# A change to a kernel

A Trainium2 kernel in raw Bass. Each change is traced through the code before it is run; then its result is given, and at the end why.

## The inputs

From the reference program:

~~~python
kernel_name = 'mk_sandwich_d1_jaxref_r4_b61a87'
_drawn_inputs = setup_inputs
def setup_inputs(seed: int=0):
    np.random.seed(seed)
    _w = jnp.asarray
    def _L0_attn_setup():
        import jax, jax.numpy as jnp
        import numpy as np
        N_IN = 256
        KSIZE = 31
        PAD_L = 30
        HEADS = 16
        key = jax.random.key(seed)
        k1, k2 = jax.random.split(key)
        B, T, C = (2, 512, N_IN)
        x = jax.random.normal(k1, (B, T, C), dtype=jnp.float32)
        w_lin = jax.random.normal(k2, (HEADS * KSIZE, C), dtype=jnp.float32) * (1.0 / np.sqrt(C))
        return {'x': x, 'w_lin': w_lin}
    _L0_attn_in = _L0_attn_setup()
    def _L0_ffn_setup():
        import jax, jax.numpy as jnp
        import numpy as np
        HIDDEN = 256
        MOE_FF = 128
        SHARED_FF = 704
        NUM_EXPERTS = 16
        TOP_K = 2
        NORM_TOPK = True
        key = jax.random.key(seed)
        ks = jax.random.split(key, 8)
        s = 0.02
        return {'layer_input': jax.random.normal(ks[0], (1, 512, HIDDEN), dtype=jnp.float32), 'gate_w': jax.random.normal(ks[1], (NUM_EXPERTS, HIDDEN), dtype=jnp.float32) * s, 'w_gate_up': jax.random.normal(ks[2], (NUM_EXPERTS, HIDDEN, 2 * MOE_FF), dtype=jnp.float32) * s, 'w_down': jax.random.normal(ks[3], (NUM_EXPERTS, MOE_FF, HIDDEN), dtype=jnp.float32) * s, 'shared_w_gate': jax.random.normal(ks[4], (SHARED_FF, HIDDEN), dtype=jnp.float32) * s, 'shared_w_up': jax.random.normal(ks[5], (SHARED_FF, HIDDEN), dtype=jnp.float32) * s, 'shared_w_down': jax.random.normal(ks[6], (HIDDEN, SHARED_FF), dtype=jnp.float32) * s, 'shared_gate_w': jax.random.normal(ks[7], (1, HIDDEN), dtype=jnp.float32) * s}
    _L0_ffn_in = _L0_ffn_setup()
    _d = {'L0_attn_x': _L0_attn_in['x'], 'L0_attn_w_lin': _L0_attn_in['w_lin'], 'L0_ffn_gate_w': _L0_ffn_in['gate_w'], 'L0_ffn_w_gate_up': _L0_ffn_in['w_gate_up'], 'L0_ffn_w_down': _L0_ffn_in['w_down'], 'L0_ffn_shared_w_gate': _L0_ffn_in['shared_w_gate'], 'L0_ffn_shared_w_up': _L0_ffn_in['shared_w_up'], 'L0_ffn_shared_w_down': _L0_ffn_in['shared_w_down'], 'L0_ffn_shared_gate_w': _L0_ffn_in['shared_gate_w']}
    _x0 = _d['L0_attn_x']
    _d['L0_attn_x'] = jax.random.normal(jax.random.fold_in(jax.random.key(seed), 1), (4, 2048, 256), dtype=_x0.dtype)
    del _x0
    return _d
def setup_inputs(seed=0):
    import zlib
    import numpy as np
    out = dict(_drawn_inputs(seed))
    spreads = {}
    factors = {}
    for name, (base, spread) in spreads.items():
        noise = np.random.default_rng([zlib.crc32(name.encode()), seed]).standard_normal(out[name].shape)
        drawn = base * np.exp(spread * noise) if base else spread * noise
        out[name] = jnp.asarray(drawn.astype(out[name].dtype))
    for name, factor in factors.items():
        out[name] = (out[name] * factor).astype(out[name].dtype)
    return out
~~~

## The kernel

This version passes the check below. Parts that the changes do not touch are left out, as marked.

~~~python
from contextlib import ExitStack
import concourse.bass as bass
from concourse import mybir
F32 = mybir.dt.float32
F32R = mybir.dt.float32r
BF16 = mybir.dt.bfloat16
U32 = mybir.dt.uint32
I32 = mybir.dt.int32
ALU = mybir.AluOpType
ACT = mybir.ActivationFunctionType
AX = mybir.AxisListType
P = 128
BATCH, SEQ, C = 4, 2048, 256
T = BATCH * SEQ
HEADS, KS, HC = 16, 31, 16
CC = C // P
J = 32
HALVES = 2
NB = T // J // HALVES
NBB = SEQ // J
HS, NG = 4, 4
SLOT_C = C // HS
MW = SLOT_C + HS
CB = 8
NCH = NB // CB
NT = T // P
FF, E, MF = 704, 16, 128
FT = 6
FL = FF - (FT - 1) * P
GW = 18
TOPK = 2
NBLK = T * TOPK // P + E - 1
SLOTS = (NBLK + 1) * P
NBK = NBLK + 1
# ... lines 35 to 38 left out
def build_program(nc, x, xp, wd, gw, wsh, wdn, we, out):
    first_d = nc.dram_tensor("first_stores", [8, P, 4], F32).ap()
    xn_d = nc.dram_tensor("xn_scratch", [BATCH, NBB + 1, J, C], F32).ap()
    yn_d = nc.dram_tensor("yn_scratch", [NT, P, C], F32).ap()
    ynt_d = nc.dram_tensor("ynt_scratch", [NT, P, CC, P], F32).ap()
    x2_d = nc.dram_tensor("x2_scratch", [NT, P, C], F32).ap()
    sh_d = nc.dram_tensor("shared_scratch", [4 * FIRST, P, C], F32).ap()
    yg_d = nc.dram_tensor("expert_rows", [SLOTS, C], F32).ap()
    with ExitStack() as ctx:
        def sb(name, shape, dt=F32):
            return ctx.enter_context(nc.sbuf_tensor(name, shape, dt))
        ident = sb("ident", [P, P])
        ones = sb("ones", [P, P])
        neg_half = sb("neg_half", [P, 4])
        eps = sb("eps", [P, 4])
        logits = sb("logits", [P, NT, GW])
        slots = sb("slots", [P, NT, TOPK], U32)
        share = sb("share", [P, NT, TOPK])
        shgate = sb("shgate", [P, NT])
        ids = sb("ids", [P, NBK], U32)
        block_expert = sb("block_expert", [1, NBK + 12], I32)
        pb = [ctx.enter_context(nc.psum_tensor(f"bank{i}", [P, 512], F32)) for i in range(8)]
        top = TopTwo(nc, logits, sb, ctx.enter_context(nc.semaphore("top_step")))
        low = Area(ctx, nc, "low_parts", 4 * (CC * 2 * FF + FT * C))
        split = [sb("gh", [P, CC, 2 * FF], F32R), low.put("gl", [P, CC, 2 * FF], F32R, 0),
                 sb("dh", [P, FT, C], F32R), low.put("dl", [P, FT, C], F32R, 4 * CC * 2 * FF)]
        raw = low.put("graw", [P, CC, 2 * FF], F32, 0), low.put("draw", [P, FT, C], F32, 4 * CC * 2 * FF)
        sems = {n: ctx.enter_context(nc.semaphore("sh_" + n)) for n in Shared.SEMS}
# ... lines 67 to 86 stand in the diff
        ctx.enter_context(nc.sbuf_tensor(name, [P, size // 4 + 8], F32))
    def put(self, name, shape, dt, at):
        return self.nc.alloc_sbuf_tensor_at(name, shape, dt, offset=self.start + at)
class TopTwo:
    EARLY = NT - 8
    def __init__(self, nc, logits, sb, s_step):
        self.nc, self.logits, self.s_step, self.steps = nc, logits, s_step, 0
        self.iota = sb("iota_i", [P, E], I32)
        self.rev = sb("rev", [P, E])
        self.best = sb("best", [P, TOPK, NT])
        self.which = sb("which", [P, TOPK, NT])
# ... lines 98 to 104 left out
    def find(self, ve, lo, hi, pick, rest):
        v, n = self.nc.vector, hi - lo
        lg = self.logits[:, lo:hi, 0:E]
        rv = self.rev[:, None, :].to_broadcast([P, n, E])
        for k in range(TOPK):
            src = lg if k == 0 else rest[:]
            best, which = self.best[:, k, lo:hi], self.which[:, k, lo:hi]
            self.done(ve, v.tensor_reduce(best, src, AX.X, ALU.max))
            self.done(ve, v.tensor_tensor(pick[:], src, self.over_experts(best, n), ALU.is_equal))
            self.done(ve, v.tensor_tensor(pick[:], pick[:], rv, ALU.mult))
            self.done(ve, v.tensor_reduce(which, pick[:], AX.X, ALU.max))
            if k == 0:
                self.done(ve, v.tensor_tensor(pick[:], rv, self.over_experts(which, n), ALU.is_equal))
                self.done(ve, v.scalar_tensor_tensor(rest[:], pick[:], -3e38, lg, ALU.mult, ALU.add))
def skewed(eng, count, *work):
    lead, lag = max(0, *(o for o, _ in work)), max(0, *(-o for o, _ in work))
    def step(i, q):
# ... lines 122 to 125 left out
    turns = (count - lead - lag) // U
    for i in range(-lead, lag):
        step(i, i % 2)
    with eng.Fori(0, turns) as k:
        for u in range(U):
# ... lines 131 to 137 stand in the diff
    with ExitStack() as ctx:
        def sb(name, shape, dt=F32):
            return ctx.enter_context(nc.sbuf_tensor(name, shape, dt))
        def sem(name):
            return ctx.enter_context(nc.semaphore(name))
# ... lines 143 to 150 left out
        st = sb("st", [P, 2, 2, 6])
        mv = sb("mv", [P, 2, 2, 2])
# ... lines 153 to 185 left out
        block = ctx.enter_context(nc.Block())
# ... lines 187 to 212 left out
        def _(sp):
# ... lines 214 to 248 left out
            def taps_step(h, i):
                at(h, i + 4, load_x)
                at(h, i + 2, store_xn)
                if h == 0 and i == 0:
                    sp.dma_start(gws[:], gw).then_inc(s["gw_in"], 16)
                    sp.wait_ge(s["zeros"], 1)
                    for a in range(BATCH):
                        sp.dma_start(xn_d[a, 0], zero[0:J, 0:C]).then_inc(s["padded"], 16)
            def product_step(h, i):
                at(h, i + 2, load_xs)
                at(h, i, load_xr)
# ... lines 260 to 266 stand in the diff
                    for n in range(2):
                        load_turned(sp, sems, turned[0], ynt_d, n)
            flow(taps_step, product_step)
            for q in range(2):
                for name in ("x2_out", "yn_out", "ynt_out"):
                    sp.wait_ge(s[f"{name}{q}"], HALVES * NCH * 8 - (32 if name == "ynt_out" else 0))
        @block.gpsimd
        def _(po):
# ... lines 275 to 352 left out
        def _(ve):
# ... lines 354 to 426 left out
            def taps_step(h, i):
# ... lines 428 to 430 left out
                if h == 0 and i == -2:
                    for c in range(CC):
                        ve.wait_ge(s["w_hi"], c + 1)
                        nc.vector.tensor_tensor(wl[:, c], wraw[:, c], wh[:, c].bitcast(F32), ALU.subtract).then_inc(s["w_lo"], 1)
            def product_step(h, i):
# ... lines 436 to 442 stand in the diff
            ve.wait_ge(s["lg_ok"], top.EARLY + 2)
            top.find(ve, 0, top.EARLY, pick, rest)
        @block.scalar
        def _(act):
            for c in range(CC):
                act.dma_start(wraw[:, c], wd[:, c]).then_inc(s[f"w_in{c}"], 16)
# ... lines 449 to 509 left out
            def taps_step(h, i):
# ... lines 511 to 518 left out
                if h == 0 and 0 <= i < 4:
                    part = slice(i % 2 * FF, i % 2 * FF + FF)
# ... lines 521 to 525 left out
                if h == 0 and 8 <= i < 12:
                    part = slice(i % 2 * FF, i % 2 * FF + FF)
                    nc.scalar.activation(gh[:, i // 2 - 4, part], graw[:, i // 2 - 4, part], ACT.Copy).then_inc(s["g_hi"], 1)
                if h == 0 and 12 <= i < 15:
                    nc.scalar.activation(dh[:, 2 * i - 24:2 * i - 22], draw[:, 2 * i - 24:2 * i - 22], ACT.Copy
                                         ).then_inc(s["g_hi"], 1)
            def product_step(h, i):
                at(h, i - 6, put_logits)
# ... lines 534 to 540 stand in the diff
        def _(pe):
            for name, credit in (("psl_full", 4), ("pse_full", 4), ("pso_full", 2)):
                pe.sem_inc(s[name], credit)
            pe.wait_ge(s["ident_ok"], 1)
            def turn_x(n):
                if n == NPR:
                    pe.wait_ge(s["av_ok"], (NCH - 1) * 2 + 4)
                for u in range(2):
# ... lines 549 to 551 left out
                    for c in range(CC):
                        ins = nc.tensor.transpose(psx[u][:, c * P:(c + 1) * P], xn[:, n % 2, u, c * P:(c + 1) * P], ident[:])
# ... lines 554 to 594 left out
            def turn_yn(n):
                for t in range(2):
# ... lines 597 to 599 left out
                    for c in range(CC):
                        ins = nc.tensor.transpose(psy[t][:, c * P:(c + 1) * P], yn[:, n % 2, t, c * P:(c + 1) * P], ident[:])
                    ins.then_inc(s["psy_full"], 1)
            def router(n):
# ... lines 604 to 606 left out
                for t in range(2):
                    for c in range(CC):
                        ins = nc.tensor.matmul(psy[t][:, 0:GW], ynt[:, n % 2, t, c], gws[:, c, :],
                                               start=(c == 0), stop=(c == CC - 1))
                    ins.then_inc(s["psg_full"], 1)
            def taps_step(h, i):
                at(h, i - 2, turn_e)
                at(h, i + 1, turn_x)
                at(h, i, taps)
            def product_step(h, i):
                at(h, i - 6, router)
# ... lines 618 to 640 stand in the diff
    @staticmethod
    def result(n, t):
        bank = 4 if n < FIRST else 4 + 2 * (n % 2)
        return bank + t // 2, slice(t % 2 * C, t % 2 * C + C)
    def split_high(self, act, n):
        split_high(self.nc, act, self.s, self.yt, self.yh, n)
    def silu(self, act, n, m):
        f, k = self.size(m), m % 2
        act.wait_ge(self.s["gu_full"], n * FT + m + 1)
        self.nc.scalar.activation(self.sg[0:f, k], self.pb[2 * k][0:f, :], ACT.Silu).then_inc(self.s["sg_ok"], 1)
# ... lines 651 to 654 left out
    def leave(self, act, n, to):
        act.wait_ge(self.s["dn_full"], n + 1)
        for t in range(4):
            o, done = to(t)
            bank, part = self.result(n, t)
            self.nc.scalar.activation(o, self.pb[bank][:, None, part], ACT.Copy,
                                      scale=self.shgate[:, n * 4 + t:n * 4 + t + 1]).then_inc(done, 1)
    def split_low(self, ve, n):
        split_low(self.nc, ve, self.s, self.yt, self.yh, self.yl, n)
    def gated(self, ve, n, m):
        f, k = self.size(m), m % 2
        ve.wait_ge(self.s["sg_ok"], n * FT + m + 1)
        up = self.pb[2 * k + 1][:] if m < FT - 1 else self.pb[2 * k][FL:2 * FL, :]
        self.nc.vector.tensor_tensor(self.hf[0:f, k], self.sg[0:f, k], up, ALU.mult).then_inc(self.s["hf_ok"], 1)
    def inner_low(self, ve, n, m):
        f, k, g = self.size(m), m % 2, (m + FT * n) % 4
        ve.wait_ge(self.s["hh_ok"], n * FT + m + 1)
# ... lines 672 to 684 stand in the diff
                for w, y in ((self.gh, self.yh), (self.gh, self.yl), (self.gl, self.yh)):
# ... lines 686 to 692 stand in the diff
        terms = ((self.hh, self.dh), (self.hh, self.dl), (self.hl, self.dh))
        if m == FT - 1:
            terms = terms[0:2]
        for t in range(4):
            bank, part = self.result(n, t)
            o = self.pb[bank][:, part]
            for j, (a, w) in enumerate(terms):
                ins = self.nc.tensor.matmul(o, a[:, g, t * P:(t + 1) * P], w[:, m, :],
                                            start=(m == 0 and t % 2 == 0 and j == 0), stop=(m == FT - 1 and j == 1),
                                            skip_group_check=True)
# ... lines 703 to 710 stand in the diff
                    self.gate_up(pe, n, m + 2)
                elif n + 1 < hi:
                    self.gate_up(pe, n + 1, m + 2 - FT)
                between(n, m)
                self.down(pe, n, m)
def split_high(nc, act, sems, yt, yh, n):
    act.wait_ge(sems[f"yt_in{n % 2}"], n // 2 * 16 + 16)
    nc.scalar.activation(yh[:, n % 2].rearrange("p c (t n) -> p t c n", t=4), yt[:, n % 2], ACT.Copy).then_inc(sems["yh_ok"], 1)
def split_low(nc, ve, sems, yt, yh, yl, n):
    ve.wait_ge(sems["yh_ok"], n + 1)
    nc.vector.tensor_tensor(yl[:, n % 2].rearrange("p c (t n) -> p t c n", t=4), yt[:, n % 2],
                            yh[:, n % 2].bitcast(F32).rearrange("p c (t n) -> p t c n", t=4),
                            ALU.subtract).then_inc(sems["yl_ok"], 1)
def load_turned(eng, sems, yt, ynt_d, n):
    if n > 1:
        eng.wait_ge(sems["yl_ok"], n - 1)
    eng.dma_start(yt[:, n % 2], ynt_d[n * 4:n * 4 + 4].rearrange("t p c n -> p t c n")).then_inc(sems[f"yt_in{n % 2}"], 16)
def gather_rows(nc, to, yn_d, ids, b):
    return nc.gpsimd.indirect_dma_start(out=to, out_offset=None, in_=yn_d.rearrange("n p c -> (n p) c"),
                                        in_offset=bass.IndirectOffsetOnAxis(ap=ids[:, b:b + 1], axis=0))
GROUP = 5
LISTS = NT * TOPK
GROUPS = -(-LISTS // GROUP)
LIST_FROM = 8
# ... lines 735 to 742 stand in the diff
    with ExitStack() as ctx:
        def sb(name, shape, dt=F32):
            return ctx.enter_context(nc.sbuf_tensor(name, shape, dt))
        eraw = sb("eraw", [P, 2, 3 * C])
# ... lines 747 to 776 left out
        below = parts.put("below", [P, P], F32, half_h + 8192)
        below_r = parts.put("below_r", [P, P], F32R, half_h + 8704)
        ones_r = parts.put("ones_r", [P, P], F32R, half_h + 9216)
        pick = parts.put("pick", [P, LATE, E], F32, half_h + 9728)
# ... lines 781 to 791 stand in the diff
                if e > 1:
                    sp.wait_ge(s["e_lo"], e - 1)
                sp.dma_start(eraw[:, e % 2:e % 2 + 1], we[e:e + 1].rearrange("e p w -> p e w")).then_inc(s[f"e_in{e % 2}"], 16)
            for n in range(FIRST):
                for m in range(FT):
# ... lines 797 to 829 left out
        def _(act):
# ... lines 831 to 838 left out
            def leave(n):
                if n > 0:
                    act.wait_ge(s_kept, n * 16)
                sh.leave(act, n, lambda t: (so[:, t:t + 1], s["so_ok"]))
            for n in range(FIRST):
                for m in range(FT):
# ... lines 845 to 848 left out
                    sh.inner_high(act, n, m)
                    if m == 2:
                        sh.split_high(act, n + 1)
                    if k in COPY_AT:
# ... lines 853 to 859 stand in the diff
            def done(ins):
                top.done(ve, ins)
            def choose():
                top.find(ve, top.EARLY, NT, pick, rest)
                v.tensor_tensor(gap[:], best[:, 1], best[:, 0], ALU.subtract).then_inc(s["gap_ok"], 1)
# ... lines 865 to 868 left out
                v.tensor_tensor(both[:], hot[0][:], hot[1][:], ALU.add).then_inc(s["both_ok"], 1)
# ... lines 870 to 881 left out
                v.tensor_copy(cs[:, :, half:NT], pb[7][:].rearrange("p (t e) -> p e t", e=E)).then_inc(s["cs_ok"], 1)
# ... lines 883 to 919 left out
                v.tensor_scalar(bcol[:], bcol[:], float(E - 1), None, ALU.min).then_inc(s["bcol_ok"], 1)
# ... lines 921 to 975 left out
        def _(pe):
            hb = both[:].rearrange("p t e -> p (t e)")
            def sums(of):
                for k in range(2):
                    nc.tensor.matmul(pb[6 + k][:], of[:], hb[:, 512 * k:512 * k + 512], start=True, stop=True).then_inc(s["sums_ok"], 1)
# ... lines 981 to 988 left out
            def between(n, m):
# ... lines 990 to 997 left out
                if k == 9:
                    pe.wait_ge(s["bcol_ok"], 1)
                    for c in range(NBT):
                        ins = nc.tensor.matmul(pb[7][0:1, c * P:(c + 1) * P], bcol[:, c:c + 1], ident[:], start=True, stop=True)
                    ins.then_inc(s["turn_ok"], 1)
                if 0 <= k - LIST_FROM - 1 < GROUPS:
# ... lines 1004 to 1011 stand in the diff
        def sem(name):
            return ctx.enter_context(nc.semaphore(name))
        R = 8
        xg2 = sb("xg2", [P, R // 2, C])
        xh = sb("xh", [P, 2, C], F32R)
        xl = sb("xl", [P, 2, C], F32R)
        sg = sb("esg", [P, 2, P])
# ... lines 1019 to 1044 stand in the diff
            return xg[:, r] if r < R // 2 else xg2[:, r - R // 2]
        def parts(n, r, *work):
            for ahead, f in work:
                if not isinstance(n, int) or 0 <= n + ahead < NBK:
                    f(n + ahead, (r + ahead) % R)
        @block.sync
        def _(sp):
            def store(b, r):
                sp.wait_ge(s["yo_ok"], b + 3)
                sp.dma_start(yg_d[bass.ds(b * P, P)] if not isinstance(b, int) else yg_d[b * P:b * P + P], yo[:, r]
                             ).then_inc(yo_out[r], 16)
            for k in range(R):
                sp.dma_start(first_d[k], ones[:, 0:4]).then_inc(yo_out[k], 16)
            steps(sp, lambda n, r: parts(n, r, (-2, store)))
            for k in range(R):
# ... lines 1060 to 1091 stand in the diff
                    for a, w in ((xh, eh), (xh, el), (xl, eh)):
# ... lines 1093 to 1115 stand in the diff
            def silu(b, r):
                act.wait_ge(s["gu_full"], b + 1)
                nc.scalar.activation(sg[:, r % 2], pg[r % 2][:, 0:MF], ACT.Silu).then_inc(s["sg_ok"], 1)
# ... lines 1119 to 1124 stand in the diff
            for name in ("xl_ok", "hm_ok", "hl_ok", "yo_ok"):
                ve.sem_inc(s[name], 2)
            def x_low(b, r):
                ve.wait_ge(s["xh_ok"], b + 1)
                nc.vector.tensor_tensor(xl[:, r % 2], px[r % 2][:, 0:C], xh[:, r % 2].bitcast(F32), ALU.subtract).then_inc(s["xl_ok"], 1)
            def gated(b, r):
                ve.wait_ge(s["sg_ok"], b + 1)
                nc.vector.tensor_tensor(hm[:, r % 2], sg[:, r % 2], pg[r % 2][:, MF:2 * MF], ALU.mult).then_inc(s["hm_ok"], 1)
            def h_low(b, r):
                ve.wait_ge(s["hh_ok"], b + 1)
                nc.vector.tensor_tensor(hl[:, r % 2], ph[r % 2][:, 0:P], hh[:, r % 2].bitcast(F32), ALU.subtract).then_inc(s["hl_ok"], 1)
            def leave(b, r):
# ... lines 1137 to 1152 stand in the diff
            kept += not own
    order += [(CHUNKS - 1) * 2, (CHUNKS - 1) * 2 + 1]
    UNITS = len(order)
    place = {unit: i for i, unit in enumerate(order)}
    steps = [(n, m) for n in range(FIRST, CHUNKS) for m in range(FT)]
    finish_at = {steps[k + 4]: sums_at[at] for k, at in enumerate(steps) if at in sums_at and k + 4 < len(steps)}
    centre_at = {steps[k + 1]: sums_at[at] for k, at in enumerate(steps) if at in sums_at and k + 1 < len(steps)}
    with ExitStack() as ctx:
        def sb(name, shape, dt=F32):
            return ctx.enter_context(nc.sbuf_tensor(name, shape, dt))
        y = sb("cy", [P, R, 2, TOPK, C])
        x2 = sb("cx2", [P, R, 2, C])
        ff = sb("cff", [P, R, 2, C])
# ... lines 1166 to 1176 stand in the diff
        def _(sp):
            for i in range(UNITS + 4):
                if i < UNITS:
                    r, unit = i % R, order[i]
                    if i >= R:
# ... lines 1182 to 1186 left out
                    sp.dma_start(x2[:, r], x2_d[2 * unit:2 * unit + 2].rearrange("t p c -> p t c")).then_inc(s[f"in{r}"], 16)
                if i >= 4:
                    j = i - 4
                    sp.wait_ge(s["o_ok"], j * 2 + 2)
                    sp.dma_start(out_t[2 * order[j]:2 * order[j] + 2].rearrange("t p c -> p t c"), x2[:, j % R]
                                 ).then_inc(s[f"o_out{j % R}"], 16)
            for r in range(R):
# ... lines 1194 to 1199 stand in the diff
                    po.wait_ge(s["s2_ok"], (i - R) * 2 + 2)
                for t in range(2):
                    for j in range(TOPK):
                        nc.gpsimd.indirect_dma_start(out=y[:, r, t, j], out_offset=None, in_=yg_d,
                                                     in_offset=bass.IndirectOffsetOnAxis(ap=slots[:, 2 * unit + t, j:j + 1], axis=0)
                                                     ).then_inc(s[f"y_in{r}"], 16)
            def scales(i):
                r = i % R
                po.wait_ge(s["mv_ok"], i * 2 + 2)
                nc.gpsimd.tensor_tensor(rstd[:, r], mv[:, r, :, 1], eps[:, 0:2], ALU.add).then_inc(s["var_ok"], 1)
                po.wait_ge(s["var_ok"], i + 1)
                nc.gpsimd.tensor_tensor(rstd[:, r], rstd[:, r], neg_half[:, 0:2], ALU.pow).then_inc(s["dev_ok"], 1)
            for i in range(UNITS + AHEAD):
                if i >= AHEAD:
                    scales(i - AHEAD)
                if i < UNITS:
# ... lines 1216 to 1222 stand in the diff
                    act.wait_ge(s["mv_ok"], i * 2 + t + 1)
                    nc.scalar.activation(ff[:, r, t], ff[:, r, t], ACT.Identity, scale=-1.0,
                                         bias=mv[:, r, t, 0:1]).then_inc(s["z_ok"], 1)
            def leave(n):
                at = [place[2 * n], place[2 * n + 1]]
                if at[1] >= R:
                    act.wait_ge(s["o_ok"], (at[1] - R) * 2 + 2)
                sh.leave(act, n, lambda t: (ff[:, at[t // 2] % R, t % 2:t % 2 + 1], s["so_ok"]))
            for n in range(FIRST, CHUNKS):
                for m in range(FT):
# ... lines 1233 to 1236 left out
                    if m == 1 and n > FIRST:
                        leave(n - 1)
                    if m == 3 and n + 2 < CHUNKS:
                        load_turned(act, sems, turned[0], ynt_d, n + 2)
# ... lines 1241 to 1247 stand in the diff
        def _(ve):
            def sums(i):
                r, unit = i % R, order[i]
                ve.wait_ge(s[f"y_in{r}"], (i // R + 1) * 64)
                if unit < EARLY:
                    ve.wait_ge(s[f"in{r}"], loads_of(i) * 16)
                for t in range(2):
                    k = 2 * unit + t
                    if unit >= EARLY:
                        ve.wait_ge(s["so_ok"], k - 2 * EARLY + 1)
                    nc.vector.scalar_tensor_tensor(ff[:, r, t], y[:, r, t, 0], share[:, k:k + 1, 0], ff[:, r, t],
                                                   ALU.mult, ALU.add).then_inc(s["s1_ok"], 1)
                for t in range(2):
                    k = 2 * unit + t
                    ve.wait_ge(s["s1_ok"], i * 2 + t + 1)
                    nc.vector.scalar_tensor_tensor(ff[:, r, t], y[:, r, t, 1], share[:, k:k + 1, 1], ff[:, r, t],
# ... lines 1264 to 1269 stand in the diff
                    nc.vector.bn_aggr(mv[:, r, t], st[:, r, t]).then_inc(s["mv_ok"], 1)
            def finish(i):
                r = i % R
                ve.wait_ge(s[f"in{r}"], loads_of(i) * 16)
                ve.wait_ge(s["dev_ok"], i + 1)
                for t in range(2):
                    ve.wait_ge(s["z_ok"], i * 2 + t + 1)
                    nc.vector.scalar_tensor_tensor(x2[:, r, t], ff[:, r, t], rstd[:, r, t:t + 1], x2[:, r, t],
                                                   ALU.mult, ALU.add).then_inc(s["o_ok"], 1)
            for n in range(FIRST, CHUNKS):
                for m in range(FT):
                    sh.gated(ve, n, m)
                    if m == 1 and n + 1 < CHUNKS:
                        sh.split_low(ve, n + 1)
                    if (n, m) in finish_at:
                        finish(finish_at[n, m])
# ... lines 1286 to 1297 stand in the diff
def _layouts(i):
    import numpy as np
    taps = i["L0_attn_w_lin"].reshape(HEADS, KS, C)
    ring = np.concatenate([taps, taps[:, KS - 1:]], 1)[:, [(k - 1) % J for k in range(2 * J)]]
    ring = ring.reshape(HEADS, 2 * J, HS, NG, HC).swapaxes(3, 4).reshape(HEADS, 2 * J, C)
    wd = ring.transpose(2, 1, 0).reshape(CC, P, 2 * J, HEADS).transpose(1, 0, 2, 3)
    g = np.concatenate([i["L0_ffn_gate_w"], i["L0_ffn_shared_gate_w"], np.zeros((GW - E - 1, C), "f")], 0)
    gw = g.T.reshape(CC, P, GW).transpose(1, 0, 2)
    gate, up = i["L0_ffn_shared_w_gate"], i["L0_ffn_shared_w_up"]
    rows = [a[m * P:(m + 1) * P] for m in range(FT) for a in (gate, up)]
    wsh = np.concatenate(rows, 0).T.reshape(CC, P, 2 * FF).transpose(1, 0, 2)
    dn = np.concatenate([i["L0_ffn_shared_w_down"].T, i["L0_ffn_shared_w_down"].T[FF - FL:]], 0)
    wdn = dn.reshape(FT, P, C).transpose(1, 0, 2)
    gu = i["L0_ffn_w_gate_up"].reshape(E, CC, P, 2 * MF).transpose(0, 2, 1, 3).reshape(E, P, CC * 2 * MF)
    we = np.concatenate([gu, i["L0_ffn_w_down"]], 2)
    xp = i["L0_attn_x"].reshape(BATCH, SEQ, HS, NG, HC).swapaxes(3, 4).reshape(BATCH, SEQ, C)
# ... lines 1314 to 1324 left out
    result = run_bass_kernel_spmd(nc, [arrays], core_ids=[0])
    return result.results[0]["out"]
~~~

## The check

Each version is built for the chip and then run in the instruction-level simulator with its race detector on. The run must end, and the outputs must be finite and agree with the reference within bounds. A version can fail by a data race, a semaphore race, a deadlock, NaN or inf, wrong values, a read of memory that it has not written, or a refusal by the build. The simulator fills memory that was never written with NaN and refuses most reads of bytes that still belong to an earlier tile.

## Change 1, to the kernel above

~~~diff
--- before.py
+++ after.py
@@ -67,20 +67,26 @@
         rows = Area(ctx, nc, "rows", 3 * 8192)
         turned = (rows.put("yt", [P, 2, 4, CC, P], F32, 0), rows.put("yh", [P, 2, CC, 512], F32R, 8192),
                   rows.put("yl", [P, 2, CC, 512], F32R, 16384))
-        attention(nc, x, xp, wd, gw, wsh, wdn, split, raw, rows, sems, turned, xn_d, yn_d, ynt_d, x2_d, ident, ones, neg_half, eps, logits, top, pb)
+        sh = Shared(nc, sems, split, turned, ynt_d, shgate, pb)
+        attention(nc, x, xp, wd, gw, wsh, wdn, split, raw, rows, sems, turned, sh, xn_d, yn_d, ynt_d, x2_d, ident, ones, neg_half, eps, logits, top, pb)
+        work = Area(ctx, nc, "work", 3 * 8192)
+        sh.work_in(work)
+        yo = work.put("yo", [P, 8, C], F32, 16384)
         so = sb("so", [P, 4, C])
         s_kept = ctx.enter_context(nc.semaphore("kept"))
         x_full = ctx.enter_context(nc.semaphore("e_x_full"))
+        yo_out = [ctx.enter_context(nc.semaphore(f"e_yo_out{k}")) for k in range(8)]
         xg_in = [ctx.enter_context(nc.semaphore(f"e_xg_in{k}")) for k in range(8)]
         with ExitStack() as inner:
             parts = Area(inner, nc, "expert_parts", 2 * E * 3 * C * 4)
             eh = parts.put("eh", [P, E, 3 * C], F32R, 0)
             el = parts.put("el", [P, E, 3 * C], F32R, E * 3 * C * 4)
             xg = inner.enter_context(nc.sbuf_tensor("xg", [P, 4, C], F32))
-            route_and_share(nc, sems, we, split, parts, eh, el, xg, xg_in, turned, ynt_d, yn_d, logits, slots, share, shgate, ids,
-                            block_expert, ident, ones, top, so, s_kept, sh_d, pb)
-            experts(nc, eh, el, xg, xg_in, x_full, ids, first_d, yn_d, yg_d, ident, ones, block_expert, pb)
-        shared_and_combine(nc, sems, split, turned, ynt_d, x2_d, yg_d, s_kept, sh_d, neg_half, eps, slots, share, shgate, out, pb)
+            block = ctx.enter_context(nc.Block())
+            leave_last = route_and_share(nc, block, sh, sems, we, split, parts, eh, el, xg, xg_in, turned, ynt_d, yn_d, logits, slots, share, shgate, ids,
+                            block_expert, ident, ones, top, so, s_kept, sh_d, x_full, pb)
+            experts(nc, block, sh, leave_last, sems, eh, el, xg, xg_in, x_full, yo, yo_out, s_kept, ids, first_d, yn_d, yg_d, ident, ones, block_expert, pb)
+        shared_and_combine(nc, block, sh, yo_out, sems, split, turned, ynt_d, x2_d, yg_d, s_kept, sh_d, neg_half, eps, slots, share, shgate, out, pb)
 class Area:
     def __init__(self, ctx, nc, name, size):
         self.nc, self.start = nc, -(-nc.sbuf_base // 32) * 32
@@ -131,7 +137,7 @@
             step(k * U + (lag + u), (lag + u) % 2)
     for i in range(lag + U * turns, count + lag):
         step(i, i % 2)
-def attention(nc, x, xp, wd, gw, wsh, wdn, split, raw, rows, sems, turned, xn_d, yn_d, ynt_d, x2_d, ident, ones, neg_half, eps, logits, top, pb):
+def attention(nc, x, xp, wd, gw, wsh, wdn, split, raw, rows, sems, turned, sh, xn_d, yn_d, ynt_d, x2_d, ident, ones, neg_half, eps, logits, top, pb):
     x_blk = xp.rearrange("(h u) (b j) c -> h (u b) j c", h=HALVES, j=J)
     x_nat = x.rearrange("a (n p) c -> (a n) p c", p=P)
     NPR = J // 2
@@ -260,7 +266,7 @@
                 at(h, i - 2, store_x2)
                 at(h, i - 4, store_yn)
                 at(h, i - 5, store_ynt)
-                if h == 1 and i == NCH:
+                if h == 1 and i == 8:
                     sp.wait_ge(s["psl_full"], HALVES * NPR * 2 + 4)
                     for n in range(2):
                         sp.wait_ge(s[f"ynt_first{n}"], 32)
@@ -436,7 +442,7 @@
                 at(h, i + 1, masked)
                 at(h, i - 1, divided)
                 at(h, i - 2, moments3)
-                if h == 1 and i == NCH + 3:
+                if h == 1 and i == NCH + 1:
                     split_low(nc, ve, sems, *turned, 0)
             flow(taps_step, product_step)
             top.done(ve, nc.vector.tensor_copy(top.rev[:], top.iota[:]))
@@ -534,7 +540,7 @@
                 at(h, i - 2, centred)
                 at(h, i - 4, normal2)
                 at(h, i - 5, turned_out)
-                if h == 1 and i == NCH + 3:
+                if h == 1 and i == NCH - 2:
                     split_high(nc, act, sems, turned[0], turned[1], 0)
             flow(taps_step, product_step)
         @block.tensor
@@ -618,23 +624,27 @@
                 at(h, i, lambda n: products(n, 0))
                 at(h, i - 5, turn_yn)
                 at(h, i, lambda n: products(n, 1))
+                if h == 1 and NCH + 2 <= i < NCH + 6:
+                    part = i - NCH - 2
+                    if part % 2 == 0:
+                        pe.wait_ge(s["av_ok"], HALVES * NCH * 2 + part)
+                    sh.gate_up(pe, 0, part // 2, (part % 2,))
             flow(taps_step, product_step)
 CHUNKS = T // 512
 FIRST = 7
 LATER = CHUNKS - FIRST
 class Shared:
-    SEMS = "yt_in0 yt_in1 yh_ok yl_ok gu_full sg_ok hf_ok hh_ok hl_ok dn_full".split()
-    def __init__(self, ctx, nc, name, sems, split, turned, ynt_d, shgate, pb):
-        def sb(n, shape, dt=F32):
-            return ctx.enter_context(nc.sbuf_tensor(name + n, shape, dt))
+    SEMS = "yt_in0 yt_in1 yh_ok yl_ok gu_full sg_ok hf_ok hh_ok hl_ok dn_full so_ok e_lo".split()
+    def __init__(self, nc, sems, split, turned, ynt_d, shgate, pb):
         self.nc, self.ynt_d, self.shgate, self.pb = nc, ynt_d, shgate, pb
         self.gh, self.gl, self.dh, self.dl = split
         self.yt, self.yh, self.yl = turned
-        self.sg = sb("sg", [P, 2, 512])
-        self.hf = sb("hf", [P, 2, 512])
-        self.hh = sb("hh", [P, 4, 512], F32R)
-        self.hl = sb("hl", [P, 4, 512], F32R)
         self.s = sems
+    def work_in(self, area):
+        self.sg = area.put("sg", [P, 2, 512], F32, 0)
+        self.hf = area.put("hf", [P, 2, 512], F32, 4096)
+        self.hh = area.put("hh", [P, 4, 512], F32R, 8192)
+        self.hl = area.put("hl", [P, 4, 512], F32R, 16384)
     @staticmethod
     def size(m):
         return P if m < FT - 1 else FL
@@ -672,13 +682,13 @@
         low = self.hl[0:f, g] if m < FT - 1 else self.hh[FL:2 * FL, g]
         self.nc.vector.tensor_tensor(low, self.hf[0:f, k], self.hh[0:f, g].bitcast(F32), ALU.subtract
                                      ).then_inc(self.s["hl_ok"], 1)
-    def gate_up(self, pe, n, m):
+    def gate_up(self, pe, n, m, halves=(0, 1)):
         k = m % 2
         if m == 0:
             pe.wait_ge(self.s["yl_ok"], n + 1)
         if n * FT + m > 1:
             pe.wait_ge(self.s["hf_ok"], n * FT + m - 1)
-        for half in range(2 if m < FT - 1 else 1):
+        for half in halves if m < FT - 1 else (0,):
             col = (2 * m + half) * P
             j = 0
             for c in range(CC):
@@ -686,7 +696,8 @@
                     ins = self.nc.tensor.matmul(self.pb[2 * k + half][:], w[:, c, col:col + P], y[:, n % 2, c, :],
                                                 start=(j == 0), stop=(j == 5))
                     j += 1
-        ins.then_inc(self.s["gu_full"], 1)
+        if 1 in halves:
+            ins.then_inc(self.s["gu_full"], 1)
     def down(self, pe, n, m):
         g = (m + FT * n) % 4
         pe.wait_ge(self.s["hl_ok"], n * FT + m + 1)
@@ -703,8 +714,9 @@
         if m == FT - 1:
             ins.then_inc(self.s["dn_full"], 1)
     def products(self, pe, lo, hi, between):
-        self.gate_up(pe, lo, 0)
-        self.gate_up(pe, lo, 1)
+        if lo > 0:
+            self.gate_up(pe, lo, 0)
+            self.gate_up(pe, lo, 1)
         for n in range(lo, hi):
             for m in range(FT):
                 if m + 2 < FT:
@@ -735,8 +747,8 @@
 COPY_AT = {4 + 2 * e: e for e in range(13)} | {36: 13, 38: 14, 40: 15}
 LOW_AT = {5 + 2 * e: e for e in range(13)} | {37: 13, 39: 14, 41: 15}
 LOAD_AT = {2 * e: e for e in range(15)} | {38: 15}
-def route_and_share(nc, sems, we, split, parts, eh, el, xg, xg_in, turned, ynt_d, yn_d, logits, slots, share, shgate, ids,
-                    block_expert, ident, ones, top, so, s_kept, sh_d, pb):
+def route_and_share(nc, block, sh, sems, we, split, parts, eh, el, xg, xg_in, turned, ynt_d, yn_d, logits, slots, share, shgate, ids,
+                    block_expert, ident, ones, top, so, s_kept, sh_d, x_full, pb):
     NBT = -(-NBK // P)
     LATE = NT - top.EARLY
     rev, best = top.rev, top.best
@@ -781,11 +793,9 @@
         rest = parts.put("rest", [P, LATE, E], F32, half_h + 10240)
         in_row = parts.put("in_row", [P, 2 * GROUP, P], BF16, 15 * 3 * C * 4)
         in_blk = parts.put("in_blk", [P, 2 * GROUP, 2, NBK], BF16, (E + 13) * 3 * C * 4)
-        names = """so_ok e_in0 e_in1 e_hi e_lo iota_ok below_ok gap_ok exp_ok both_ok sums_ok cs_ok bcol_ok turn_ok
+        names = """e_in0 e_in1 e_hi iota_ok below_ok gap_ok exp_ok both_ok sums_ok cs_ok bcol_ok turn_ok
             rows_ok listed_ok rowed_ok taken_ok ids_ok""".split()
-        s = {n: ctx.enter_context(nc.semaphore("r_" + n)) for n in names}
-        sh = Shared(ctx, nc, "s_", sems, split, turned, ynt_d, shgate, pb)
-        block = ctx.enter_context(nc.Block())
+        s = {n: ctx.enter_context(nc.semaphore("r_" + n)) for n in names} | {n: sems[n] for n in ("so_ok", "e_lo")}
         @block.sync
         def _(sp):
             def load_expert(e):
@@ -853,7 +863,9 @@
                         e = COPY_AT[k]
                         act.wait_ge(s[f"e_in{e % 2}"], e // 2 * 16 + 16)
                         nc.scalar.activation(eh[:, e:e + 1], eraw[:, e % 2:e % 2 + 1], ACT.Copy).then_inc(s["e_hi"], 1)
-            leave(FIRST - 1)
+        def leave_last(act):
+            act.wait_ge(s_kept, (FIRST - 1) * 16)
+            sh.leave(act, FIRST - 1, lambda t: (so[:, t:t + 1], s["so_ok"]))
         @block.vector
         def _(ve):
             v = nc.vector
@@ -1004,8 +1016,17 @@
                     take(k - LIST_FROM - 1)
                 if m == 0 and n > 0:
                     pe.wait_ge(s["so_ok"], n * 4)
+                if k == FIRST * FT - 1:
+                    pe.sem_inc(x_full, 8)
+                    pe.wait_ge(sems["hf_ok"], FIRST * FT - 1)
+                    for b in range(2):
+                        pe.wait_ge(xg_in[b], 16)
+                        for c in range(CC):
+                            ins = nc.tensor.transpose(pb[b][:, c * P:(c + 1) * P], xg[:, b, c * P:(c + 1) * P], ident[:])
+                        ins.then_inc(x_full, 1)
             sh.products(pe, 0, FIRST, between)
-def experts(nc, eh, el, xg, xg_in, x_full, ids, first_d, yn_d, yg_d, ident, ones, block_expert, pb):
+        return leave_last
+def experts(nc, block, sh, leave_last, sems, eh, el, xg, xg_in, x_full, yo, yo_out, s_kept, ids, first_d, yn_d, yg_d, ident, ones, block_expert, pb):
     with ExitStack() as ctx:
         def sb(name, shape, dt=F32):
             return ctx.enter_context(nc.sbuf_tensor(name, shape, dt))
@@ -1019,26 +1040,19 @@
         hm = sb("ehm", [P, 2, P])
         hh = sb("ehh", [P, 2, P], F32R)
         hl = sb("ehl", [P, 2, P], F32R)
-        yo = sb("yo", [P, R, C])
         names = "xh_ok xl_ok gu_full sg_ok hm_ok ht_full hh_ok hl_ok y_full yo_ok".split()
         s = {n: sem("e_" + n) for n in names}
         s["x_full"] = x_full
-        yo_out = [sem(f"e_yo_out{k}") for k in range(R)]
-        block = ctx.enter_context(nc.Block())
         px, pg, ph, py = pb[0:2], pb[2:4], pb[4:6], pb[6:8]
         AHEAD = R - 2
         FROM = 2
         TO = FROM + (NBK - AHEAD - FROM) // R * R
-        def steps(eng, step, enter=None):
-            for n in range(-2, FROM):
+        def steps(eng, step, first=0):
+            for n in range(first, FROM):
                 step(n, n % R)
             with eng.Fori(0, (TO - FROM) // R) as i:
-                if enter:
-                    enter(i * R + FROM, FROM % R)
                 for u in range(R):
                     step(i * R + FROM + u, (FROM + u) % R)
-            if enter:
-                enter(TO, TO % R)
             for n in range(TO, NBK + 2):
                 step(n, n % R)
         def rows(r):
@@ -1060,32 +1074,25 @@
                 sp.wait_ge(yo_out[k], 16 + NBK // R * 16)
         @block.gpsimd
         def _(po):
+            po.wait_ge(sems["e_lo"], E)
             for b in range(R // 2, NBK):
                 if b >= R:
                     po.wait_ge(s["x_full"], b + 1)
                 gather_rows(nc, rows(b % R), yn_d, ids, b).then_inc(xg_in[b % R], 16)
         @block.tensor
         def _(pe):
-            pe.sem_inc(s["x_full"], R)
             def turn_x(b, r):
                 pe.wait_ge(xg_in[r], (b - r) * (16 // R) + 16)
                 for c in range(CC):
                     ins = nc.tensor.transpose(px[r % 2][:, c * P:(c + 1) * P], rows(r)[:, c * P:(c + 1) * P], ident[:])
                 ins.then_inc(s["x_full"], 1)
-            held, loaded = {}, []
-            def load_experts(b):
-                loaded[:] = nc.values_load_multi_w_load_instructions(
-                    block_expert[0:1, bass.ds(b, R + 4)], engines=(mybir.EngineType.PE,), min_val=0, max_val=E - 1,
-                    skip_runtime_bounds_check_because="routing clamps every block's expert to 0 .. E - 1")[1]
-            def find(_, r):
-                if loaded:
-                    held[r] = loaded.pop(0)
-            def enter(n, r):
-                load_experts(n - 2)
-                for k in range(-2, 2):
-                    find(n + k, (r + k) % R)
+            held = {}
+            def find(b):
+                held[b] = nc.values_load_multi_w_load_instructions(
+                    block_expert[0:1, b:b + 1], engines=(mybir.EngineType.PE,), min_val=0, max_val=E - 1,
+                    skip_runtime_bounds_check_because="routing clamps every block's expert to 0 .. E - 1")[1][0]
             def gate_up(b, r):
-                e = held[r]
+                e = held[b]
                 pe.wait_ge(s["xl_ok"], b + 3)
                 j = 0
                 for c in range(CC):
@@ -1093,23 +1100,27 @@
                         ins = nc.tensor.matmul(pg[r % 2][:, 0:2 * MF], a[:, r % 2, c * P:(c + 1) * P],
                                                w[:, bass.ds(e, 1), c * C:(c + 1) * C], start=(j == 0), stop=(j == 5))
                         j += 1
+                        if j == 3 and b + 1 < NBK:
+                            find(b + 1)
                 ins.then_inc(s["gu_full"], 1)
             def turn_h(b, r):
                 pe.wait_ge(s["hm_ok"], b + 3)
                 nc.tensor.transpose(ph[r % 2][:, 0:P], hm[:, r % 2], ident[:]).then_inc(s["ht_full"], 1)
             def down(b, r):
-                e = held[r]
+                e = held.pop(b)
                 pe.wait_ge(s["hl_ok"], b + 3)
                 pe.wait_ge(s["yo_ok"], b + 1)
                 for j, (a, w) in enumerate(((hh, eh), (hh, el), (hl, eh))):
                     ins = nc.tensor.matmul(py[r % 2][:, 0:C], a[:, r % 2], w[:, bass.ds(e, 1), 2 * C:3 * C],
                                            start=(j == 0), stop=(j == 2))
                 ins.then_inc(s["y_full"], 1)
-            load_experts(0)
-            steps(pe, lambda n, r: parts(n, r, (2, turn_x), (-1, turn_h), (1, gate_up), (-2, down), (2, find)), enter)
+            find(0)
+            gate_up(0, 0)
+            pe.wait_ge(sems["so_ok"], FIRST * 4)
+            for n in range(NBK + 2):
+                parts(n, n % R, (2, turn_x), (-1, turn_h), (1, gate_up), (-2, down))
         @block.scalar
         def _(act):
-            act.preload_act_table(ACT.Silu)
             def x_high(b, r):
                 act.wait_ge(s["x_full"], b + 1 + R)
                 nc.scalar.activation(xh[:, r % 2], px[r % 2][:, 0:C], ACT.Copy).then_inc(s["xh_ok"], 1)
@@ -1119,6 +1130,11 @@
             def h_high(b, r):
                 act.wait_ge(s["ht_full"], b + 1)
                 nc.scalar.activation(hh[:, r % 2], ph[r % 2][:, 0:P], ACT.Copy).then_inc(s["hh_ok"], 1)
+            act.wait_ge(sems["e_lo"], E)
+            for b in range(2):
+                x_high(b, b)
+            leave_last(act)
+            silu(0, 0)
             steps(act, lambda n, r: parts(n, r, (2, x_high), (-1, h_high), (1, silu)))
         @block.vector
         def _(ve):
@@ -1137,16 +1153,16 @@
                 ve.wait_ge(s["y_full"], b + 1)
                 ve.wait_ge(yo_out[r], (b - r) * (16 // R) + 16)
                 nc.vector.tensor_copy(yo[:, r], py[r % 2][:, 0:C]).then_inc(s["yo_ok"], 1)
-            steps(ve, lambda n, r: parts(n, r, (2, x_low), (-1, h_low), (1, gated), (-2, leave)))
-def shared_and_combine(nc, sems, split, turned, ynt_d, x2_d, yg_d, s_kept, sh_d, neg_half, eps, slots, share, shgate, out, pb):
+            steps(ve, lambda n, r: parts(n, r, (2, x_low), (-1, h_low), (1, gated), (-2, leave)), -2)
+def shared_and_combine(nc, block, sh, yo_out, sems, split, turned, ynt_d, x2_d, yg_d, s_kept, sh_d, neg_half, eps, slots, share, shgate, out, pb):
     out_t = out.rearrange("a (n p) c -> (a n) p c", p=P)
     R, AHEAD = 8, 4
     EARLY = FIRST * 2
-    OPEN = min(4, EARLY - (LATER - 1))
-    MORE = EARLY - OPEN - (LATER - 1)
+    OPEN = 3
+    MORE = (FIRST + 2, FIRST + 4, FIRST + 6)
     order, sums_at, kept = [], {}, 0
     for n in range(FIRST, CHUNKS):
-        for m in range(FT - OPEN, FT) if n == FIRST else (0, 2, 3, 5) if n - FIRST <= MORE else (2, 3, 5):
+        for m in range(FT - OPEN, FT) if n == FIRST else (0, 2, 3, 5) if n in MORE else (0, 2, 3) if n == CHUNKS - 1 else (2, 3, 5):
             own = n > FIRST and m in (2, 3)
             sums_at[n, m] = len(order)
             order.append((n - 1) * 2 + m - 2 if own else kept)
@@ -1166,11 +1182,9 @@
         st = sb("cst", [P, R, 2, 6])
         mv = sb("cmv", [P, R, 2, 2])
         rstd = sb("crstd", [P, R, 2])
-        names = "so_ok s1_ok s2_ok st_ok mv_ok var_ok dev_ok z_ok o_ok".split()
+        names = "so_ok s1_ok s2_ok s3_ok st_ok mv_ok var_ok dev_ok z_ok o_ok".split()
         names += [f"{n}{r}" for r in range(R) for n in ("y_in", "in", "o_out")]
         s = {n: ctx.enter_context(nc.semaphore("c_" + n)) for n in names}
-        sh = Shared(ctx, nc, "c_", sems, split, turned, ynt_d, shgate, pb)
-        block = ctx.enter_context(nc.Block())
         def loads_of(i):
             return sum(2 if order[j] < EARLY else 1 for j in range(i % R, i + 1, R))
         @block.sync
@@ -1194,6 +1208,8 @@
                 sp.wait_ge(s[f"o_out{r}"], UNITS // R * 16)
         @block.gpsimd
         def _(po):
+            for k in range(8):
+                po.wait_ge(yo_out[k], 16 + NBK // 8 * 16)
             def gather(i):
                 r, unit = i % R, order[i]
                 if i >= R:
@@ -1216,7 +1232,6 @@
                     gather(i)
         @block.scalar
         def _(act):
-            act.preload_act_table(ACT.Silu)
             def centred(i):
                 r = i % R
                 for t in range(2):
@@ -1241,7 +1256,6 @@
                     if (n, m) in centre_at:
                         centred(centre_at[n, m])
             left = [i for i in range(UNITS) if i not in centre_at.values()]
-            leave(CHUNKS - 1)
             for i in left:
                 centred(i)
         @block.vector
@@ -1264,6 +1278,32 @@
                                                    ALU.mult, ALU.add).then_inc(s["s2_ok"], 1)
                 for t in range(2):
                     ve.wait_ge(s["s2_ok"], i * 2 + t + 1)
+                    nc.vector.bn_stats(st[:, r, t], ff[:, r, t]).then_inc(s["st_ok"], 1)
+                for t in range(2):
+                    ve.wait_ge(s["st_ok"], i * 2 + t + 1)
+                    nc.vector.bn_aggr(mv[:, r, t], st[:, r, t]).then_inc(s["mv_ok"], 1)
+            def routed_sums(i):
+                r = i % R
+                ve.wait_ge(s[f"y_in{r}"], (i // R + 1) * 64)
+                for t in range(2):
+                    k = 2 * order[i] + t
+                    nc.vector.tensor_scalar(ff[:, r, t], y[:, r, t, 0], share[:, k, 0:1], None, ALU.mult).then_inc(s["s1_ok"], 1)
+                for t in range(2):
+                    k = 2 * order[i] + t
+                    ve.wait_ge(s["s1_ok"], i * 2 + t + 1)
+                    nc.vector.scalar_tensor_tensor(ff[:, r, t], y[:, r, t, 1], share[:, k:k + 1, 1], ff[:, r, t],
+                                                   ALU.mult, ALU.add).then_inc(s["s2_ok"], 1)
+            def last_sums(i):
+                r, first = i % R, i * 2 - UNITS * 2 + 4
+                ve.wait_ge(sems["dn_full"], CHUNKS)
+                for t in range(2):
+                    k = 2 * order[i] + t
+                    bank, part = sh.result(CHUNKS - 1, first + t)
+                    ve.wait_ge(s["s2_ok"], i * 2 + t + 1)
+                    nc.vector.scalar_tensor_tensor(ff[:, r, t], pb[bank][:, part], shgate[:, k:k + 1], ff[:, r, t],
+                                                   ALU.mult, ALU.add).then_inc(s["s3_ok"], 1)
+                for t in range(2):
+                    ve.wait_ge(s["s3_ok"], first + t + 1)
                     nc.vector.bn_stats(st[:, r, t], ff[:, r, t]).then_inc(s["st_ok"], 1)
                 for t in range(2):
                     ve.wait_ge(s["st_ok"], i * 2 + t + 1)
@@ -1286,12 +1326,15 @@
                     if (n, m) in sums_at:
                         sums(sums_at[n, m])
                     sh.inner_low(ve, n, m)
-            for i in range(UNITS):
-                if i not in finish_at.values() and i not in sums_at.values():
-                    sums(i)
-            for i in range(UNITS):
+                    if n == CHUNKS - 1 and m in (3, 4):
+                        routed_sums(UNITS - 2 + m - 3)
+            for i in range(UNITS - 2):
                 if i not in finish_at.values():
                     finish(i)
+            for i in (UNITS - 2, UNITS - 1):
+                last_sums(i)
+            for i in (UNITS - 2, UNITS - 1):
+                finish(i)
         @block.tensor
         def _(pe):
             sh.products(pe, FIRST, CHUNKS, lambda n, m: None)
~~~

### Trace

1. Hunks in order.
- 67: one `Shared` before `attention`. A `work` area of 24576 bytes holds `sg`, `hf`, `hh`, `hl`, with `yo` also at 16384. `yo_out` moves out. One `Block` now spans routing, experts and combine.
- 131/260/436/534/618: the load, split-high and split-low of chunk 0 move earlier, and four half `gate_up` calls run inside attention (banks 0 to 3).
- 672 to 703: `halves` argument; `products` skips its first two calls at lo = 0.
- 735 to 1004: shared `so_ok`, `e_lo`; `leave_last` is split off; two expert transposes run at k = 41.
- 1019 to 1119: PE experts are unrolled with a `find` per block; ACT and Pool wait on `e_lo`.
- 1137 to 1286: DVE steps start at -2; `OPEN`, `MORE`, order, `routed_sums`, `last_sums`; Pool waits on `yo_out`.

2. Attention's early products. `gate_up(0, m)` reads `yh`, `yl`, `gh`, `gl`. It waits `yl_ok` >= 1, which DVE raises at i = 17 after `yh_ok` from ACT at i = 14, which needs `yt_in0` = 16 from the load at i = 8. That load waits `psl_full` 2*16*2+4 = 68 and both `ynt_first`. PE reaches part 0 at i = 18 and waits `av_ok` 64, then 66 for part 2. The wait (16-1)*2+4 = 34 for one half suggests a credit of 4 and a total of 68, so both can be met. The bank map of attention and the tenants of `rows` are left out, so nothing is claimed there. `gu_full` rises once for m = 0 and once for m = 1, since half 0 alone skips the increment. The first silus wait 1 and 2.

3. Does k = 41 overwrite live banks? The transposes write `pb[0]` and `pb[1]` after `hf_ok` >= 41, so `gated(6,4)`, index 40, is done; it was their last reader after its silu. `gate_up(6,5)` lives in bank 2. `x_full` becomes 8, then 9 and 10. `x_high(0)` and `x_high(1)` wait 9 and 10. `leave_last` waits `dn_full` 7, raised by `down(6,5)` right after those transposes, and no cycle forms.

4. Experts' start. PE `gate_up(0,0)` waits `xl_ok` 3 (credit 2 plus `x_low(0)`), and DVE reaches `x_low(0)` at n = -2, after `gated(6,5)`, so bank 2 is free. PE then waits `so_ok` 28 before the banks read by `leave_last` (4 to 7) are rewritten. ACT does `x_high` 0 and 1, `leave_last`, `silu(0,0)`, then n = 0 gives `x_high(2)`, `silu(1)`. `turn_x(2)` into bank 0 follows the `xl_ok` 3 wait. Counts close. `find(0)` feeds block 0; each `gate_up(b)` finds b+1 at j == 3, and the last is b = 143 with b+1 < 144 false. Keys are popped in `down(b)`; live values stay few.

5. Memory reused between routing and experts: `xg2`, `xh` may fall on `eraw`. Pool and ACT both wait `e_lo` = 16 first, so the last `eraw` subtraction is done. The other routing buffers are partly unseen.

6. Memory reused by combine: `cy`, `cx2`, `cff` fall on `eh`, `el`. SP gets there only after `sp.wait_ge(yo_out[k], 16 + NBK // R * 16)` = 304 on all eight. Pool waits the same value. ACT's `leave` writes `ff` only after `dn_full` 8, and matmuls complete in program order; its `centred` writes `ff` only after `mv_ok`, which DVE raises behind its `sums`. DVE's first `sums` waits `y_in`. These close.

7. Combine's order. OPEN = 3 gives 3 units at n = 7, 4 each at 9, 11, 13, 3 each at 8, 10, 12, 14, 3 at 15: 30, plus 2 = 32. Own units 16, kept 14 = EARLY. Good. `last_sums` at i = 30, 31: first = 0 and 2, so banks 6 and 7 of chunk 15; one PSUM tensor, `ff` in SBUF, legal on DVE. `s3_ok` is waited 1 to 4. `st_ok` and `mv_ok` still run in order i. `ff` slots 6 and 7 were last used by units 22 and 23, finished by (14,3), before `routed_sums` at (15,3) and (15,4). No cycle: Pool's `scales(30)` needs `mv_ok` from `last_sums`, which needs PE and nothing that Pool does after `scales(30)`.

8. The `work` area itself: `hl` is 4*512*4 = 8192 bytes at 16384, and `yo` is 8*256*4 = 8192 bytes at the same 16384. `hl[:, g]` covers `yo` slots 2g and 2g+1. At entry: `leave(0,0)` writes `yo[:,0]` over `hl[:,0]` after `y_full` from PE, whose earlier reads of `hl` are complete in order. That side holds.

9. At exit, who orders the last stores of `yo` before the new `hl`? Blocks 136 to 143 sit in slots 0 to 7. SP waits `yo_ok` b+3 and starts a DMA that reads `yo[:, r]`, incrementing `yo_out[r]`. DVE's last `leave(143, 7)` waits only the previous turn of slot 7: (143-7)*2+16 = 288, which is block 135's store.
DVE then goes straight into combine with no block end between: `sh.gated(7,0)` waits `sg_ok` 43, and `sh.inner_low(7,0)` waits `hh_ok` 43 and writes `hl[0:f, g]` with g = (0+42) % 4 = 2, which is `yo` slots 4 and 5, blocks 140 and 141.
The chain behind `hh_ok` 43: `hf_ok` 43, `sg_ok` 43, `gu_full` 43, PE `gate_up(7,0)` with `yl_ok` 8 and `hf_ok` 41. None of these descends from a store's completion. (7,1) has g = 3, slots 6 and 7, the store of block 143; (7,2) has g = 0, slots 0 and 1.

10. Could something else cover it? `y_in` depends on Pool's new `yo_out` waits, but the first `sums` is at (7,3), since m runs over `range(FT - OPEN, FT)` = 3 to 5; by then three `hl` slots are overwritten. At (7,0) `finish_at` has nothing. SP's 304 waits reach DVE through `in0`, which it too first waits for at (7,3). The left-out ACT lines stand unchanged from a version in which this function received no `yo_out`, so they cannot wait on it. PE's `between` here is `lambda n, m: None`. Per the Trainium skill's DMA page, only the full completion count says that a DMA has finished with its data; issue does not. The DMA read and the DVE write are unordered.

11. In time the write comes after roughly a dozen 512-column matmuls, so the store may well have ended and values may be right; that is luck of timing, not an order. Any race detector that works from orderings sees a SBUF write after a read with nothing between them.

12. Weighing: counts, banks and order of the rest close where visible. The fault met first is the overlap of `yo` and `hl`: the DVE write in `inner_low(7,0)` against SP's stores of blocks 140 and 141. The forecast is a data race; the doubt is whether the detector judges order or only overlap in time.

Verdict before the run: it fails with a data race (chance of passing: 27 in 100).

### Result

The version failed with a data race.

~~~text
RaceCondition: Single-core race (core 0)
WRITE(hl_8420) without proper synchronization with prior op READ(yo_8421) that updates e_yo_out4 to 304, but this WRITE only waited on e_yo_out4 >= 288. The prior op is SDMA packets on HWDGE queue of SP (qSPDynamicHW) engines 0,1,2,3,4,5,6,7,8,9,10,11,12,13,14,15 (#537 on engine 0).
Prior Instruction I-10858 :  SP DMACopy wait:S[e_yo_ok]>=143 out=[dt.float32@expert_rows_set+4587520:[[256, 128], [1, 256]]] in=[dt.float32@yo_8421_set+1024:[[2048, 128], [1, 256]]] queue=qSPDynamicHW mode=Copy oob_is_err=True cce_op=AluOpType.bypass single_packet=False ant_dge_precooked=True  update:S[e_yo_out4]+=16
Current Instruction I-19221 : DVE TensorTensor wait:S[sh_hh_ok]>=43 out=[dt.float32r@hl_8420_set+1024:[[2048, 128], [1, 512]]] in=[dt.float32@hf_8418_set:[[1024, 128], [1, 512]], dt.float32@hh_8419_set+1024:[[2048, 128], [1, 512]]] op=AluOpType.subtract  update:S[sh_hl_ok]++1
~~~

## Trying a fix

Step 9 found it: `inner_low(7,0)`, the DVE TensorTensor into `hl` row 2, meets the SP read of `yo` slot 4, block 140 (`e_yo_ok` >= 143, `e_yo_out4` to 304). DVE's 288 covers block 132 only. DVE itself must wait for 304 on every slot.

~~~diff
--- before.py
+++ after.py
@@ -1317,4 +1317,6 @@
                     nc.vector.scalar_tensor_tensor(x2[:, r, t], ff[:, r, t], rstd[:, r, t:t + 1], x2[:, r, t],
                                                    ALU.mult, ALU.add).then_inc(s["o_ok"], 1)
+            for k in range(8):
+                ve.wait_ge(yo_out[k], 16 + NBK // 8 * 16)
             for n in range(FIRST, CHUNKS):
                 for m in range(FT):
~~~

Each slot gets 16 from `first_d` and 18 stores of 16, so 304 is its exact final count, and all four rows of `hl` become ordered after the reads of `yo`. DVE has raised every `yo_ok` before it waits, so SP can finish and no cycle forms. No memory is added. What remains is a fault further on in the combine, which the first race hid; its bank, slot and count order closes where printed. Chance of passing: 84 in 100.

The patched version passed the check.

The run confirms that DVE's full count removes the reported race, in the simulator and not on a chip. The patch cures the fault with a little more order than needed: `gated(7,0)`, whose `hf` shares nothing with `yo`, also waits. The wait could stand before `inner_low(7,0)`. "DVE itself must wait for 304 on every slot" is too strict: a DVE wait on a semaphore that another engine raises after its own full-count waits would order the write too. "DVE's 288 covers block 132 only" is too narrow: it covers slot 4's stores up to block 132.

## Why change 1 failed

The rule that decides the case comes from the Trainium skill's DMA page and the message: less than the full count does not show completion, and a compute instruction that rewrites the bytes must be ordered after that completion. SP and Pool waiting for 304 does not by itself order DVE: the race report shows that DVE has only 288 behind it at `inner_low(7,0)`, and Pool's `y_in`, which does follow 304, is first waited for at (7,3).

Before the change, experts and combine had separate Blocks, with SP of experts ending on its full-count waits; that the Block end was the barrier is likely. The order is missing on a chip too, so a late store would send wrong rows; not run.

The trace in hindsight. Steps 8 to 10 decided it: the shared offset 16384, the wait of 288 against 304, g = 2 on slots 4 and 5, and the search for any other cover. The recount agrees, including 30 + 2 = 32 units, `finish` of unit 23 at (14,3) and `x_full` 8, 9, 10. One detail is false: step 4 says that `leave_last` reads banks 4 to 7, but `result` gives bank 4 for n = 6 and adds t // 2, so it reads banks 4 and 5 only. The conclusion stands, since PE waits `so_ok` 28 before it writes any of banks 4 to 7. The doubt in step 12, whether the detector judges order or overlap in time, is settled: it names the missing count. Step 2's `av_ok` total of 68 was inferred from a constant, steps 5 and 6 guessed which buffers fall on which, and step 10's ACT lines were left out. The patched version passing supports those closures in the simulator. The trace named no second fault.

To carry over. When a change overlays two buffers and merges Blocks, look for the full count of the last DMA that reads the old bytes behind each first new write, either in the writer's own waits or through the semaphores that it waits on; a full-count wait on SP or Pool orders DVE only if DVE then waits for something raised after it.
